# A change to a kernel

A Trainium2 kernel in raw Bass. Each change is traced through the code before it is run; then its result is given, and at the end why.

## The inputs

The reference program's inputs, by name, type and shape:

~~~text
L0_attn_x: float32 [4, 512, 256]
L0_attn_wq_codes: float32 [256, 2048]
L0_attn_wq_scales: float32 [8, 2048]
L0_attn_bq: float32 [2048]
L0_attn_wk_codes: float32 [256, 2048]
L0_attn_wk_scales: float32 [8, 2048]
L0_attn_bk: float32 [2048]
L0_attn_wv_codes: float32 [256, 2048]
L0_attn_wv_scales: float32 [8, 2048]
L0_attn_bv: float32 [2048]
L0_attn_wo_codes: float32 [2048, 256]
L0_attn_wo_scales: float32 [64, 256]
L0_attn_bo: float32 [256]
L0_ffn_W: float32 [256, 256]
L0_ffn_gate_w: float32 [8, 256]
L0_ffn_A: float32 [8, 16, 256]
L0_ffn_B: float32 [8, 256, 16]
L0_c: float32 [4, 256]
L0_wmod: float32 [256, 1536]
~~~

## The kernel

This version passes the check below. Parts that the changes do not touch are left out, as marked.

~~~python
import concourse.bass as bass
from concourse import mybir
from contextlib import ExitStack
def kernel_body(
    nc: bass.Bass,
    x: bass.AP,
    wq_codes: bass.AP,
    wq_scales: bass.AP,
    bq: bass.AP,
    wk_codes: bass.AP,
    wk_scales: bass.AP,
    bk: bass.AP,
# ... lines 13 to 25 left out
):
# ... lines 27 to 31 left out
    B, S, D = x.shape
    FEAT = wq_codes.shape[1]
    HD = 128
    P = 128
    PAIRS = FEAT // (2 * HD)
    PW = 2 * HD
    DC = D // P
    QT = S // P
# ... lines 40 to 42 left out
    SPP = SPB * B
    EXP, RANK = lora_a.shape[0], lora_a.shape[1]
    ER = EXP * RANK
    O = ffn_w.shape[0]
    LORA_ALPHA = 16.0
    EPS = 1e-5
    MODS = wmod.shape[1] // P
    SA, CA, GA, SB, CB, GB = (DC * i for i in range(6))
    NT = B * QT
    SCORE_SCALE = float(HD) ** -0.5
    assert D == 256 and S == 512 and ER == P and B == 4
    with ExitStack() as ctx:
        def sb(name, shape, dt=f32):
            return ctx.enter_context(nc.sbuf_tensor(name, shape, dt))
        def sem(name):
            return ctx.enter_context(nc.semaphore(name))
        ident = sb("ident", [P, P])
        x_nat = sb("x_nat", [P, NT, D])
        hT_hi = sb("hT_hi", [P, DC, B * S], f32r)
        hT_lo = sb("hT_lo", [P, DC, B * S], f32r)
# ... lines 63 to 75 stand in the diff
        v_lo = sb("v_lo", [P, 2, QT, PW], f32r)
        v32 = sb("v32", [P, 2, PW])
        prob = sb("prob", [P, QT, S])
        pT_hi = sb("pT_hi", [P, 2, QT, S], f32r)
        pT_lo = sb("pT_lo", [P, 2, QT, S], f32r)
        o_hi, o_lo = sb("o_hi", [P, S], f32r), sb("o_lo", [P, S], f32r)
        neg_max = sb("neg_max", [P, QT])
# ... lines 83 to 116 stand in the diff
        hot1 = sb("hot1", [P, QT, EXP])
# ... lines 118 to 125 stand in the diff
        score_ps = [bank("score0"), bank("score1")]
# ... lines 127 to 137 stand in the diff
        ln_step, ln_var, ln_rstd, z_ok = (sem(n) for n in ("ln_step", "ln_var", "ln_rstd", "z_ok"))
        h_tr, h_ev, h_hi, h_lo = (sem(n) for n in ("h_tr", "h_ev", "h_hi", "h_lo"))
        w_prod = {m: sem(f"w{m}_prod") for m in "qkvo"}
        wq_scaled = sem("wq_scaled")
        w_hi_ok = {m: sem(f"w{m}_hi_ok") for m in "qkvo"}
        w_ok = {m: sem(f"w{m}_ok") for m in "qkvo"}
        q_mm, q_hi_ok, q_ok = sem("q_mm"), sem("q_hi_ok"), sem("q_ok")
        k_mm, k_hi_ok, k_ok = sem("k_mm"), sem("k_hi_ok"), sem("k_ok")
        v_mm, v_hi_ok, v32_ok, v_ok = sem("v_mm"), sem("v_hi_ok"), sem("v32_ok"), sem("v_ok")
# ... lines 147 to 153 stand in the diff
        stored = [sem("stored0"), sem("stored1")]
# ... lines 155 to 160 stand in the diff
            return slice(b * S, (b + 1) * S)
        def ag_view(u):
            return (qv_ps, ky_ps)[u][:, 0:2 * (ER + EXP)].rearrange("p (t n) -> p t n", t=2)
# ... lines 164 to 177 stand in the diff
                    sp.dma_start(codes[m][:, :, :], rows[:, bass.ds(2 * p, 2), :]).then_inc(ld_w[m], 16)
# ... lines 179 to 185 left out
                for c in range(DC):
                    start = PW * p + c * NB * FEAT
                    src = bass.AP(SCALES[m].tensor, start, [[FEAT, NB], [0, BLK], [1, PW]])
# ... lines 189 to 202 stand in the diff
                    load_weights(m, p)
                sp.wait_ge(w_ok["o"], 2 * p)
                load_weights("o", p)
# ... lines 206 to 211 stand in the diff
                sp.dma_start(rows, res[:, i % 2]).then_inc(stored[i % 2], 16)
            for u in range(2):
                sp.wait_ge(stored[u], 16 * B)
        @block.gpsimd
        def _(pool):
            pool.memset(ident[:, :], 0.0).then_inc(ident_0, 1)
            pool.wait_ge(ident_0, 1)
            pool.affine_select(out=ident[:, :], in_=ident[:, :], compare_op=ALU.not_equal, fill=1.0,
                               base=0, pattern=[[-1, P]], channel_multiplier=1).then_inc(ident_ok, 1)
# ... lines 221 to 226 stand in the diff
                pool.tensor_tensor(rstd[:, par], var_eps[:, par], minus_half[:, :].to_broadcast([P, QT]),
                                   ALU.pow).then_inc(ln_rstd, 1)
# ... lines 229 to 235 left out
            def parts(m, p, j):
                if m == "v":
                    cut, done = (slice(None), slice(None), slice(None)), p
                elif m == "o":
                    cut, done = (slice(None), j, slice(None)), 2 * p + j
                else:
                    cut, done = (slice(None), slice(None), slice(j * HD, (j + 1) * HD)), 2 * p + j
                pool.wait_ge(w_prod[m], p + 1)
# ... lines 244 to 256 stand in the diff
                pool.tensor_tensor(v_lo[:, par, 2 * half:2 * half + 2, :], v32[:, :, :],
                                   v_hi[:, par, 2 * half:2 * half + 2, :].bitcast(f32), ALU.subtract).then_inc(v_ok, 1)
# ... lines 259 to 273 stand in the diff
                        if s < 6:
                            product("vqko"[s - 2], p + 1)
                        else:
                            pool.wait_ge(k_mm, n + 1)
                            parts("q", p + 1, s - 6)
                            parts("k", p + 1, s - 6)
                    if not (last and s >= SPP - SPB):
# ... lines 281 to 287 stand in the diff
            for b in range(B):
# ... lines 289 to 312 stand in the diff
                act.activation(q_hi[:, :], qv_ps[:, :], ACT.Identity, bias=bias_now[:, 0, j:j + 1]).then_inc(q_hi_ok, 1)
# ... lines 314 to 316 left out
            def v_high(count, par, half):
# ... lines 318 to 322 left out
                act.activation(v32[:, :, :], ps, ACT.Copy).then_inc(v32_ok, 1)
            def count_is_late(count):
                return not (isinstance(count, int) and count == 1)
# ... lines 326 to 335 stand in the diff
                    n = SPP * p + s
                    start, end = first and s == 0, last and s == SPP - 1
                    for i in range(QT):
                        act.wait_ge(max_ok, QT * n + i + 1)
                        if not start:
# ... lines 341 to 346 stand in the diff
                                       bias=bias_now[:, 2, (s - 1) % 2:(s - 1) % 2 + 1]).then_inc(o_hi_ok, 1)
                    def prob_high(i):
                        act.wait_ge(p_tr, QT * n + i + 1)
                        act.activation(pT_hi[:, s % 2, :, i * P:(i + 1) * P],
                                       tr_ps[i % 2][:, :].rearrange("p (k q) -> p k q", k=QT), ACT.Copy).then_inc(p_hi_ok, 1)
                    if s == 0 and not start:
                        act.wait_ge(o_hi_ok, n)
                    prob_high(0)
                    if s == 0:
                        act.activation(bias_now[:, 2], bias[:, 2, bass.ds(2 * p, 2)], ACT.Copy).then_inc(bias_ok, 1)
                        act.wait_ge(bias_ok, 2 * p + 2)
                    if not end:
                        q_high(n + 2, (s + 1) % 2)
                    prob_high(1)
# ... lines 361 to 366 stand in the diff
                            act.wait_ge(k_hi_ok, n + 2)
                        v_high(n + 3, (batch_of(s) + 1) % 2, s % 2)
                    if s == SPP - 2 and not last:
                        act.activation(bias_now[:, 0:2], bias[:, 0:2, bass.ds(2 * p + 2, 2)], ACT.Copy).then_inc(bias_ok, 1)
                        act.wait_ge(bias_ok, 2 * p + 3)
                    if s == 2 and not last:
                        scale_codes(p + 1)
            pair(0, first=True)
# ... lines 375 to 383 stand in the diff
                    if b >= 2:
                        act.wait_ge(f_mm, 2 * (b - 1))
                    act.activation(h2T[:, b % 2, c], tr_ps[c][:, :], ACT.Identity, bias=modT[:, SB + c, b:b + 1],
                                   scale=modT[:, CB + c, b:b + 1]).then_inc(z2_ev, 1)
                act.wait_ge(margin_ok, b + 1)
                act.activation(top[:, 4], top[:, 3], ACT.Exp).then_inc(e2_ok, 1)
                act.wait_ge(hw_tr, b + 1)
# ... lines 391 to 414 stand in the diff
                dve.wait_ge(ln_step, steps[0])
                for t in range(QT):
                    dve.bn_aggr(mv[:, par, t], stats[:, par, t]).then_inc(ln_step, 1)
# ... lines 418 to 434 stand in the diff
                link(dve.tensor_scalar(tmp[1], src, 0.0, 2.0, ALU.is_ge, ALU.mult))
# ... lines 436 to 459 stand in the diff
                                         op0=ALU.add, op1=ALU.subtract).then_inc(q_ok, 1)
# ... lines 461 to 468 left out
            def y_add(count, b, c, fresh):
                ps = (y_ps, ky_ps)[c]
                dve.wait_ge(y_mm, count)
                if fresh:
                    dve.tensor_copy(yT[:, c, tokens(b)], ps[:, :]).then_inc(y_ok, 1)
                else:
                    dve.tensor_tensor(yT[:, c, tokens(b)], ps[:, :], yT[:, c, tokens(b)], ALU.add).then_inc(y_ok, 1)
# ... lines 476 to 485 left out
            def pair(p, first=False, last=False):
# ... lines 487 to 492 stand in the diff
                                          negate=True).then_inc(max_ok, 1)
                    def inverse(i):
                        dve.wait_ge(exp_ok, QT * n + i + 1)
                        dve.reciprocal(inv_sum[:, i:i + 1], row_sum[:, i:i + 1]).then_inc(inv_ok, 1)
                    def prob_low(i):
                        dve.wait_ge(p_hi_ok, QT * n + i + 1)
                        dve.tensor_tensor(pT_lo[:, s % 2, :, i * P:(i + 1) * P],
# ... lines 500 to 505 stand in the diff
                    inverse(1)
# ... lines 507 to 512 stand in the diff
                    if not end:
                        q_low(n + 2, head_slice(p, s + 1))
                    prob_low(1)
                    if not end:
                        k_low(n + 2, head_slice(p, s + 1))
# ... lines 518 to 538 stand in the diff
                    t = b * QT + 2 * u
                    dve.tensor_tensor(x_nat[:, t:t + 2], score_ps[1][:, :].rearrange("p (t d) -> p t d", t=2),
                                      x_nat[:, t:t + 2], ALU.add).then_inc(x1_ok, 1)
# ... lines 542 to 547 stand in the diff
                chained[0] += 1
                ins.then_inc(router_step, 1)
# ... lines 550 to 583 left out
            def result(b):
                for u in range(2):
# ... lines 586 to 589 left out
                    dve.tensor_tensor(res[:, u], (o_ps, y_ps)[u][:, :].rearrange("p (t d) -> p t d", t=2),
# ... lines 591 to 597 stand in the diff
                router(b)
# ... lines 599 to 602 left out
        def _(pe):
            def three(dst, a, b_, first, last, group_check=True):
                (a_hi, a_lo), (b_hi, b_lo) = a, b_
                pe.matmul(dst, a_hi, b_hi, start=first, stop=False)
# ... lines 607 to 640 stand in the diff
                    ins = three(dst[:, :], (w_hi[m][cut], w_lo[m][cut]),
                                (hT_hi[:, c, tokens(b)], hT_lo[:, c, tokens(b)]), c == 0, c == DC - 1)
                return ins
            def project_v(b, half):
                for t in range(2):
                    first = b * S + (2 * half + t) * P
                    for c in range(DC):
                        cut = (slice(None), c, slice(first, first + P))
# ... lines 649 to 676 stand in the diff
                             kt == 0, kt == QT - 1)
# ... lines 678 to 680 left out
            def pair(p, first=False, last=False):
                for s in range(SPP):
# ... lines 683 to 690 left out
                    for i in range(QT):
# ... lines 692 to 696 left out
# ... lines 697 to 710 stand in the diff
                            ins = pe.transpose(tr_ps[i % 2][:, kt * P:(kt + 1) * P], prob[:, i, kt * P:(kt + 1) * P], ident[:, :])
                        ins.then_inc(p_tr, 1)
                    transpose_probs(0)
                    if not end:
                        if first:
                            pe.wait_ge(h_lo, DC * (batch_of(nxt) + 1 if nxt else B))
                        if s >= SPP - 1 or s == 0:
# ... lines 718 to 723 stand in the diff
                            pe.wait_ge(w_ok["k"], 2 * p + (3 if s else 2))
                        if not early:
                            pe.wait_ge(y_ok, DC * (n - 1))
# ... lines 727 to 736 left out
                    if not start:
# ... lines 738 to 740 left out
                        if not early:
                            pe.wait_ge(y_ok, DC * (n - 1) - 1)
                        out_project(0, prev % 2).then_inc(y_mm, 1)
# ... lines 744 to 751 stand in the diff
            pair(PAIRS - 1, last=True)
            N = SPP * PAIRS
            pe.wait_ge(p_ok, QT * N)
            pe.wait_ge(o_ok, N - 1)
# ... lines 756 to 765 stand in the diff
                        pe.wait_ge(x1_ok, 2 * b + u)
                    pe.wait_ge(yg_ok, DC * (b + 1))
                    for t in range(2):
                        for c in range(DC):
# ... lines 770 to 776 stand in the diff
# ... lines 777 to 830 left out
~~~

## The check

Each version is built for the chip and then run in the instruction-level simulator with its race detector on. The run must end, and the outputs must be finite and agree with the reference within bounds. A version can fail by a data race, a semaphore race, a deadlock, NaN or inf, wrong values, a read of memory that it has not written, or a refusal by the build. The simulator fills memory that was never written with NaN and refuses most reads of bytes that still belong to an earlier tile.

## Change 1, to the kernel above

~~~diff
--- before.py
+++ after.py
@@ -63,13 +63,13 @@
         hT32 = sb("hT32", [P, 2, S])
         z = sb("z", [P, 2, QT, D])
         yT = sb("yT", [P, DC, B * S])
-        wmod_sb = yT[:, :, :].rearrange("p c n -> p (c n)")[:, 0:DC * MODS * P].rearrange(
-            "p (c n) -> p c n", c=DC)
+        wmod_1 = yT[:, :, 0:(GA - SA) * P]
         w_hi = {m: sb(f"w{m}_hi", [P, 2, PW], f32r) for m in "qkvo"}
         w_lo = {m: sb(f"w{m}_lo", [P, 2, PW], f32r) for m in "qkvo"}
-        codes = {m: sb(f"w{m}_c", [P, 2, PW]) for m in "qkvo"}
-        scales = {m: sb(f"w{m}_s", [P, 2, PW]) for m in "qkvo"}
-        w32 = {m: sb(f"w{m}_32", [P, 2, PW]) for m in "qkvo"}
+        stage = sb("stage", [P, 12, 2 * PW])
+        def staged(i):
+            return {m: stage[:, i + 3 * "qkvo".index(m)].rearrange("p (c n) -> p c n", c=2) for m in "qkvo"}
+        codes, scales, w32 = staged(0), staged(1), staged(2)
         q_hi, q_lo = sb("q_hi", [P, S], f32r), sb("q_lo", [P, S], f32r)
         k_hi, k_lo = sb("k_hi", [P, S], f32r), sb("k_lo", [P, S], f32r)
         v_hi = sb("v_hi", [P, 2, QT, PW], f32r)
@@ -83,34 +83,38 @@
         row_sum = sb("row_sum", [P, QT])
         inv_sum = sb("inv_sum", [P, QT])
         NH = FEAT // P
-        VECS = 3 * NH + DC * B + DC
+        VECS = 3 * NH + DC
+        c_raw = sb("c_raw", [B * DC, P])
         vec_raw = sb("vec_raw", [VECS, P])
         vecT = sb("vecT", [P, VECS])
         bias = vecT[:, 0:3 * NH].rearrange("p (n h) -> p n h", n=3)
-        cT = vecT[:, 3 * NH:3 * NH + DC * B].rearrange("p (c b) -> p c b", c=DC)
-        bo_sb = vecT[:, 3 * NH + DC * B:VECS]
+        bo_sb = vecT[:, 3 * NH:VECS]
         bias_now = sb("bias_now", [P, 3, 2])
-        c_exp = sb("c_exp", [P, DC, B])
-        c_silu = sb("c_silu", [P, DC, B])
+        c_exp = sb("c_exp", [P, B * DC])
+        c_silu = sb("c_silu", [P, B * DC])
         modT = sb("modT", [P, MODS, B])
-        mod_t = sb("mod_t", [P, 2, DC, B])
         gb_row = sb("gb_row", [P, B, D])
         stats = sb("stats", [P, 2, QT, 6])
         mv = sb("mv", [P, 2, QT, 2])
         rstd = sb("rstd", [P, 2, QT])
         var_eps = sb("var_eps", [P, 2, QT])
         minus_half = sb("minus_half", [P, 1])
-        w_raw = prob[:, 0].rearrange("p (c d) -> p c d", c=O // P)
-        a_raw = prob[:, 1, 0:D]
-        g_raw = prob[0:EXP, 2, 0:D]
-        b_raw = prob[:, 3, 0:O].rearrange("p (c e r) -> p c e r", c=O // P, e=EXP)
+        MOD2 = (MODS - GA) * P
+        wmod_2 = stage[:, 0:4].rearrange("p i n -> p (i n)").rearrange("p (c n) -> p c n", c=DC)
+        w_raw = stage[:, 4].rearrange("p (c d) -> p c d", c=O // P)
+        a_raw = stage[:, 5, 0:D]
+        g_raw = stage[0:EXP, 5, D:2 * D]
+        b_raw = stage[:, 6, 0:O].rearrange("p (c e r) -> p c e r", c=O // P, e=EXP)
+        mod_row = stage[0:B, 7:9].rearrange("b i n -> b (i n)")
+        guard_t = stage[0:B, 9].rearrange("b (i n) -> b i n", i=2)
+        pick = stage[0:B, 10].rearrange("k (b n) -> k b n", b=B)
+        hw = stage[:, 4].rearrange("p (t n) -> p t n", n=ER)
+        hwT = stage[:, 5]
         wT = sb("wT", [P, DC, O])
         agT = sb("agT", [P, DC, ER + EXP])
         bT = sb("bT", [P, O])
         iota8 = sb("iota8", [P, QT, EXP])
         h2T = sb("h2T", [P, 2, DC, S])
-        c_wide = h2T[:, 0].rearrange("p c (b q) -> p c b q", b=B)
-        gb_t = h2T[:, :, :, :].rearrange("p i c s -> p (i c s)").rearrange("p (i b d) -> p i b d", i=2, b=B)
         logit = sb("logit", [P, QT, EXP])
         masked = sb("masked", [P, QT, EXP])
         cand = sb("cand", [P, QT, EXP])
@@ -118,8 +122,6 @@
         hot2 = sb("hot2", [P, QT, EXP])
         top = sb("top", [P, 8, QT])
         wmat = sb("wmat", [P, QT, EXP])
-        hw = w32["q"][:, :, :].rearrange("p c (t n) -> p (c t) n", n=ER)
-        hwT = w32["k"][:, :, :].rearrange("p c n -> p (c n)")
         res = hT32[:, :, :].rearrange("p i (t d) -> p i t d", t=2)
         def bank(name):
             return ctx.enter_context(nc.psum_tensor(name, [P, S], f32))
@@ -127,11 +129,13 @@
         tr_ps = [bank("tr0"), bank("tr1")]
         qv_ps, ky_ps, o_ps, y_ps = bank("qv"), bank("ky"), bank("o"), bank("y")
         ident_0, ident_ok, iota_ok, half_ok = (sem(n) for n in ("ident_0", "ident_ok", "iota_ok", "half_ok"))
-        ld_vec, vec_tr, vec_ok, ld_wmod, ld_ffn = (sem(n) for n in ("ld_vec", "vec_tr", "vec_ok", "ld_wmod", "ld_ffn"))
+        ld_c, c_tr, ld_vec, vec_tr, vec_ok, ld_wmod, ld_wmod2, ld_ffn = (
+            sem(n) for n in ("ld_c", "c_tr", "ld_vec", "vec_tr", "vec_ok", "ld_wmod", "ld_wmod2", "ld_ffn"))
         ld_x = [sem(f"ld_x{b}") for b in range(B)]
         ld_w = {m: sem(f"ld_w{m}") for m in "qkvo"}
-        c_exped, silu_step, mod_mm, mod_ev, mod_ok, gbb_mm, gbb_ok = (
-            sem(n) for n in ("c_exped", "silu_step", "mod_mm", "mod_ev", "mod_ok", "gbb_mm", "gbb_ok"))
+        c_exped, silu_step, mod_mm, mod_ok = (sem(n) for n in ("c_exped", "silu_step", "mod_mm", "mod_ok"))
+        mod2_mm, mod2_ev, pick_ok, ga_ok, gb_ok, mod2_tr, gbb_mm, gbb_ok = (
+            sem(n) for n in ("mod2_mm", "mod2_ev", "pick_ok", "ga_ok", "gb_ok", "mod2_tr", "gbb_mm", "gbb_ok"))
         silu_ok = sem("silu_ok")
         bias_ok = sem("bias_ok")
         ffn_tr, ffn_ev = sem("ffn_tr"), sem("ffn_ev")
@@ -147,7 +151,7 @@
         s_mm, max_ok, exp_ok, inv_ok, prob_ok = (sem(n) for n in ("s_mm", "max_ok", "exp_ok", "inv_ok", "prob_ok"))
         p_tr, p_hi_ok, p_ok = sem("p_tr"), sem("p_hi_ok"), sem("p_ok")
         o_mm, o_hi_ok, o_ok = sem("o_mm"), sem("o_hi_ok"), sem("o_ok")
-        y_mm, y_ok = sem("y_mm"), sem("y_ok")
+        y_zero, y_mm, y_ok = sem("y_zero"), sem("y_mm"), sem("y_ok")
         yg_ok, x1_tr, x1_ok, z2_tr, z2_ev = (sem(n) for n in ("yg_ok", "x1_tr", "x1_ok", "z2_tr", "z2_ev"))
         ag_mm, router_step, margin_ok, e2_ok, f_mm = (sem(n) for n in ("ag_mm", "router_step", "margin_ok", "e2_ok", "f_mm"))
         hw_ok, hw_tr, hwT_ok, res_t, res_ok = (sem(n) for n in ("hw_ok", "hw_tr", "hwT_ok", "res_t", "res_ok"))
@@ -155,6 +159,7 @@
         CODES = dict(q=wq_codes, k=wk_codes, v=wv_codes, o=wo_codes)
         SCALES = dict(q=wq_scales, k=wk_scales, v=wv_scales, o=wo_scales)
         LDW = 16 * 3
+        INPUT_AT = {1: 2, 3: 3}
         def batch_of(s):
             return (s % SPP) // SPB
         def tokens(b):
@@ -164,14 +169,10 @@
         block = ctx.enter_context(nc.Block())
         @block.sync
         def _(sp):
-            for i, vec in enumerate((bq, bk, bv)):
-                sp.dma_start(vec_raw[i * NH:(i + 1) * NH, :], vec.rearrange("(h p) -> h p", p=P)).then_inc(ld_vec, 16)
-            for c in range(DC):
-                at = 3 * NH + c * B
-                sp.dma_start(vec_raw[at:at + B, :], cond[:, c * P:(c + 1) * P]).then_inc(ld_vec, 16)
-            sp.dma_start(vec_raw[VECS - DC:VECS, :], bo.rearrange("(c p) -> c p", p=P)).then_inc(ld_vec, 16)
+            sp.dma_start(c_raw[:, :], cond.rearrange("b (c p) -> (b c) p", p=P)).then_inc(ld_c, 16)
             sp.dma_start(x_nat[:, 0:QT], x[0].rearrange("(t p) d -> p t d", p=P)).then_inc(ld_x[0], 16)
-            sp.dma_start(wmod_sb, wmod.rearrange("(c p) n -> p c n", p=P)).then_inc(ld_wmod, 16)
+            cols = wmod.rearrange("(c p) n -> p c n", p=P)
+            sp.dma_start(wmod_1, cols[:, :, 0:GA * P]).then_inc(ld_wmod, 16)
             def load_weights(m, p):
                 if m == "o":
                     rows = CODES[m].rearrange("(h p) d -> p h d", p=P)
@@ -189,14 +190,11 @@
                     sp.dma_start(scales[m][:, c], src).then_inc(ld_w[m], 16)
             for m in "qkv":
                 load_weights(m, 0)
+            for i, vec in enumerate((bq, bk, bv, bo)):
+                sp.dma_start(vec_raw[i * NH:min((i + 1) * NH, VECS), :], vec.rearrange("(h p) -> h p", p=P)).then_inc(ld_vec, 16)
             for b in range(1, B):
                 sp.dma_start(x_nat[:, b * QT:(b + 1) * QT], x[b].rearrange("(t p) d -> p t d", p=P)).then_inc(ld_x[b], 16)
             load_weights("o", 0)
-            sp.dma_start(w_raw[:, :, :], ffn_w.rearrange("(c p) d -> p c d", p=P)).then_inc(ld_ffn, 16)
-            sp.dma_start(a_raw[:, :], lora_a.rearrange("e r d -> (e r) d")).then_inc(ld_ffn, 16)
-            sp.dma_start(g_raw[:, :], gate_w).then_inc(ld_ffn, 16)
-            for c in range(O // P):
-                sp.dma_start(b_raw[:, c], lora_b[:, c * P:(c + 1) * P, :].rearrange("e p r -> p e r")).then_inc(ld_ffn, 16)
             def next_pair(p):
                 for m in "vqk":
                     sp.wait_ge(w_ok[m], (1 if m == "v" else 2) * p)
@@ -206,6 +204,14 @@
             next_pair(1)
             with sp.Fori(2, PAIRS) as p:
                 next_pair(p)
+            for m in "vqk":
+                sp.wait_ge(w_ok[m], (1 if m == "v" else 2) * PAIRS)
+            sp.dma_start(wmod_2, cols[:, :, GA * P:MODS * P]).then_inc(ld_wmod2, 16)
+            sp.dma_start(w_raw, ffn_w.rearrange("(c p) d -> p c d", p=P)).then_inc(ld_ffn, 16)
+            sp.dma_start(a_raw, lora_a.rearrange("e r d -> (e r) d")).then_inc(ld_ffn, 16)
+            sp.dma_start(g_raw, gate_w).then_inc(ld_ffn, 16)
+            for c in range(O // P):
+                sp.dma_start(b_raw[:, c], lora_b[:, c * P:(c + 1) * P, :].rearrange("e p r -> p e r")).then_inc(ld_ffn, 16)
             for i in range(2 * B):
                 sp.wait_ge(res_ok, i + 1)
                 rows = out[i // 2, (i % 2) * 2 * P:(i % 2 + 1) * 2 * P, :].rearrange("(t p) d -> p t d", p=P)
@@ -221,6 +227,7 @@
             pool.memset(minus_half[:, :], -0.5).then_inc(half_ok, 1)
             for e in range(EXP):
                 pool.memset(iota8[:, :, e:e + 1], float(e)).then_inc(iota_ok, 1)
+            pool.memset(yT[:, DC - 1, tokens(B - 1)], 0.0).then_inc(y_zero, 1)
             pool.wait_ge(half_ok, 1)
             def inverse_std(i, par):
                 pool.wait_ge(ln_var, i + 1)
@@ -244,13 +251,17 @@
                 pool.tensor_tensor(w_hi[m][cut], codes[m][cut], scales[m][cut], ALU.mult).then_inc(w_hi_ok[m], 1)
                 pool.wait_ge(w_hi_ok[m], done + 1)
                 pool.tensor_tensor(w_lo[m][cut], w32[m][cut], w_hi[m][cut].bitcast(f32), ALU.subtract).then_inc(w_ok[m], 1)
+            def input_lo(b):
+                for c in range(DC):
+                    pool.wait_ge(h_hi, DC * b + c + 1)
+                    pool.tensor_tensor(hT_lo[:, c, tokens(b)], hT32[:, c], hT_hi[:, c, tokens(b)].bitcast(f32),
+                                       ALU.subtract).then_inc(h_lo, 1)
             inverse_std(0, 0)
-            for m in "qkv":
+            for m in "qv":
                 product(m, 0)
                 for j in range(1 if m == "v" else 2):
                     parts(m, 0, j)
-            for b in range(1, B):
-                inverse_std(b, b % 2)
+            inverse_std(1, 1)
             def v_low(count, par, half):
                 pool.wait_ge(v_hi_ok, count)
                 pool.wait_ge(v32_ok, count)
@@ -259,15 +270,19 @@
             v_low(1, 0, 0)
             v_low(2, 0, 1)
             product("o", 0)
-            def pair(p, last=False):
+            def pair(p, first=False, last=False):
                 for s in range(SPP):
                     n = SPP * p + s
                     for i in range(QT):
                         pool.wait_ge(inv_ok, QT * n + i + 1)
                         pool.tensor_tensor(prob[:, i], prob[:, i], inv_sum[:, i:i + 1].to_broadcast([P, S]),
                                            ALU.mult).then_inc(prob_ok, 1)
+                    if first and s in INPUT_AT:
+                        inverse_std(INPUT_AT[s], INPUT_AT[s] % 2)
+                    if first and s - 1 in INPUT_AT:
+                        input_lo(INPUT_AT[s - 1])
                     if s < 2:
-                        if not (isinstance(p, int) and p == 0):
+                        if not first:
                             pool.wait_ge(y_mm, DC * (n - 1))
                         parts("o", p, s)
                     elif not last:
@@ -281,7 +296,7 @@
                         v_low(n + 3, (batch_of(s) + 1) % 2, s % 2)
                     if s == 5 and not last:
                         parts("v", p + 1, 0)
-            pair(0)
+            pair(0, first=True)
             with pool.Fori(1, PAIRS - 1) as p:
                 pair(p)
             pair(PAIRS - 1, last=True)
@@ -289,24 +304,28 @@
                 inverse_std(B + b, b % 2)
         @block.scalar
         def _(act):
-            act.wait_ge(vec_ok, 1)
-            act.activation(c_exp[:, :, :], cT[:, :, :], ACT.Exp, scale=-1.0).then_inc(c_exped, 1)
-            act.wait_ge(mod_mm, 1)
-            act.activation(modT[:, :, :], y_ps[:, 0:MODS * B].rearrange("p (j b) -> p j b", b=B), ACT.Copy).then_inc(mod_ev, 1)
+            act.wait_ge(c_tr, 1)
+            act.activation(c_exp[:, :], o_ps[:, 0:B * DC], ACT.Exp, scale=-1.0).then_inc(c_exped, 1)
             def scale_codes(p):
                 act.wait_ge(ld_w["q"], LDW * (p + 1))
                 act.activation(codes["q"][:, :, :], codes["q"][:, :, :], ACT.Copy, scale=SCORE_SCALE).then_inc(wq_scaled, 1)
             scale_codes(0)
+            act.wait_ge(mod_mm, 1)
+            act.activation(modT[:, SA:SA + DC], ky_ps[:, 0:DC * B].rearrange("p (j b) -> p j b", b=B), ACT.Copy).then_inc(mod_ok, 1)
+            act.activation(modT[:, CA:CA + DC], ky_ps[:, DC * B:2 * DC * B].rearrange("p (j b) -> p j b", b=B), ACT.Copy,
+                           bias=1.0).then_inc(mod_ok, 1)
+            act.wait_ge(mod_ok, 2)
+            def input_high(b, c, banks):
+                act.wait_ge(h_tr, DC * b + c + 1)
+                if b:
+                    act.wait_ge(h_lo, DC * (b - 1) + c + 1)
+                for dst, done in ((hT32[:, c], h_ev), (hT_hi[:, c, tokens(b)], h_hi)):
+                    act.activation(dst, banks[c][:, :], ACT.Identity, bias=modT[:, SA + c, b:b + 1],
+                                   scale=modT[:, CA + c, b:b + 1]).then_inc(done, 1)
+            for c in range(DC):
+                input_high(0, c, tr_ps)
             act.wait_ge(vec_ok, 2)
             act.activation(bias_now[:, 0:2], bias[:, 0:2, 0:2], ACT.Copy).then_inc(bias_ok, 1)
-            act.wait_ge(mod_ok, 1)
-            for i in range(B * DC):
-                b, c = i // DC, i % DC
-                act.wait_ge(h_tr, i + 1)
-                if i >= 2:
-                    act.wait_ge(h_lo, i - 1)
-                act.activation(hT32[:, i % 2], tr_ps[i % 2][:, :], ACT.Identity, bias=modT[:, SA + c, b:b + 1],
-                               scale=modT[:, CA + c, b:b + 1]).then_inc(h_ev, 1)
             act.wait_ge(bias_ok, 1)
             def q_high(count, j):
                 act.wait_ge(q_mm, count)
@@ -326,10 +345,6 @@
             q_high(1, 0)
             k_high(1, 0)
             v_high(1, 0, 0)
-            act.wait_ge(ffn_tr, 1)
-            act.activation(wT[:, :, :], score_ps[0][:, :].rearrange("p (c o) -> p c o", c=DC), ACT.Copy).then_inc(ffn_ev, 1)
-            act.activation(agT[:, :, :], score_ps[1][:, 0:DC * (ER + EXP)].rearrange("p (c o) -> p c o", c=DC), ACT.Copy).then_inc(ffn_ev, 1)
-            act.activation(bT[:, :], o_ps[:, 0:O], ACT.Copy).then_inc(ffn_ev, 1)
             v_high(2, 0, 1)
             def pair(p, first=False, last=False):
                 for s in range(SPP):
@@ -341,6 +356,11 @@
                             act.wait_ge(p_tr, QT * (n - 1) + i + 1)
                         act.activation(prob[:, i], score_ps[i % 2][:, :], ACT.Exp, bias=neg_max[:, i:i + 1],
                                        accum_out=row_sum[:, i:i + 1]).then_inc(exp_ok, 1)
+                        if first and s - 1 in INPUT_AT and i < DC:
+                            input_high(INPUT_AT[s - 1], i, tr_ps)
+                    if start:
+                        for c in range(DC):
+                            input_high(1, c, (o_ps, y_ps))
                     if not start:
                         act.wait_ge(o_mm, n)
                         act.activation(o_hi[:, :], o_ps[:, :], ACT.Identity,
@@ -361,6 +381,10 @@
                     if not end:
                         k_high(n + 2, (s + 1) % 2)
                     prob_high(2)
+                    if end:
+                        for i in range(2):
+                            act.wait_ge(mod2_mm, i + 1)
+                            act.activation(mod_row[:, i * S:(i + 1) * S], (qv_ps, ky_ps)[i][0:B, :], ACT.Copy).then_inc(mod2_ev, 1)
                     prob_high(3)
                     if not (last and s >= SPP - SPB):
                         if s == SPP - 2:
@@ -375,9 +399,22 @@
             with act.Fori(1, PAIRS - 1) as p:
                 pair(p)
             pair(PAIRS - 1, last=True)
+            act.wait_ge(mod2_tr, 1)
+            for k, add in ((GA, 0.0), (SB, 0.0), (CB, 1.0)):
+                at = (k - GA) * B
+                act.activation(modT[:, k:k + DC], qv_ps[:, at:at + DC * B].rearrange("p (j b) -> p j b", b=B), ACT.Copy,
+                               bias=add).then_inc(mod_ok, 1)
+            for i in range(2):
+                act.wait_ge(gbb_mm, i + 1)
+                act.activation(gb_row[:, 2 * i:2 * i + 2], score_ps[i][:, :].rearrange("p (b d) -> p b d", b=2), ACT.Copy).then_inc(gbb_ok, 1)
             act.wait_ge(o_mm, SPP * PAIRS)
             act.activation(o_hi[:, :], o_ps[:, :], ACT.Identity,
                            bias=bias_now[:, 2, 1:2]).then_inc(o_hi_ok, 1)
+            act.wait_ge(ffn_tr, 1)
+            act.activation(wT[:, :, :], tr_ps[0][:, :].rearrange("p (c o) -> p c o", c=DC), ACT.Copy).then_inc(ffn_ev, 1)
+            act.activation(agT[:, :, :], tr_ps[1][:, 0:DC * (ER + EXP)].rearrange("p (c o) -> p c o", c=DC), ACT.Copy).then_inc(ffn_ev, 1)
+            act.activation(bT[:, :], qv_ps[:, 0:O], ACT.Copy).then_inc(ffn_ev, 1)
+            act.wait_ge(mod_ok, 5)
             for b in range(B):
                 for c in range(DC):
                     act.wait_ge(z2_tr, DC * b + c + 1)
@@ -391,24 +428,18 @@
                 act.activation(hwT[:, :], score_ps[0][:, :], ACT.Copy).then_inc(hwT_ok, 1)
         @block.vector
         def _(dve):
-            dve.wait_ge(vec_tr, 1)
-            dve.tensor_copy(vecT[:, NH:VECS], o_ps[:, NH:VECS]).then_inc(vec_ok, 1)
-            dve.tensor_scalar(vecT[:, 0:NH], o_ps[:, 0:NH], SCORE_SCALE, None, ALU.mult).then_inc(vec_ok, 1)
             dve.wait_ge(c_exped, 1)
-            dve.tensor_scalar(c_exp[:, :, :], c_exp[:, :, :], 1.0, None, ALU.add).then_inc(silu_step, 1)
+            dve.tensor_scalar(c_exp[:, :], c_exp[:, :], 1.0, None, ALU.add).then_inc(silu_step, 1)
             dve.wait_ge(silu_step, 1)
-            dve.reciprocal(c_exp[:, :, :], c_exp[:, :, :]).then_inc(silu_step, 1)
+            dve.reciprocal(c_exp[:, :], c_exp[:, :]).then_inc(silu_step, 1)
             dve.wait_ge(silu_step, 2)
-            dve.tensor_tensor(c_silu[:, :, :], c_exp[:, :, :], cT[:, :, :], ALU.mult).then_inc(silu_ok, 1)
-            dve.wait_ge(silu_ok, 1)
-            dve.tensor_copy(c_wide[:, :, :, :].rearrange("p c b q -> p (c b) q"),
-                            c_silu[:, :, :].rearrange("p c b -> p (c b)").unsqueeze(2).to_broadcast([P, DC * B, P])).then_inc(silu_ok, 1)
+            dve.tensor_tensor(c_silu[:, :], c_exp[:, :], o_ps[:, 0:B * DC], ALU.mult).then_inc(silu_ok, 1)
             steps = [0]
             def link(ins):
                 steps[0] += 1
                 ins.then_inc(ln_step, 1)
                 dve.wait_ge(ln_step, steps[0])
-            def normalise(i, b, par):
+            def statistics(b, par):
                 for t in range(QT):
                     dve.bn_stats(stats[:, par, t], x_nat[:, b * QT + t]).then_inc(ln_step, 1)
                 steps[0] += QT
@@ -418,17 +449,16 @@
                 steps[0] += QT
                 dve.wait_ge(ln_step, steps[0])
                 dve.tensor_scalar(var_eps[:, par], mv[:, par, :, 1], EPS, None, ALU.add).then_inc(ln_var, 1)
+            def normalise(i, b, par):
                 dve.wait_ge(ln_rstd, i + 1)
                 for t in range(QT):
                     dve.tensor_scalar(z[:, par, t], x_nat[:, b * QT + t], mv[:, par, t, 0:1], rstd[:, par, t:t + 1],
                                       ALU.subtract, ALU.mult).then_inc(z_ok, 1)
-            def h_parts(i):
-                b, c = i // DC, i % DC
-                dve.wait_ge(h_ev, i + 1)
-                dve.tensor_copy(hT_hi[:, c, tokens(b)], hT32[:, i % 2]).then_inc(h_hi, 1)
-                dve.wait_ge(h_hi, i + 1)
-                dve.tensor_tensor(hT_lo[:, c, tokens(b)], hT32[:, i % 2], hT_hi[:, c, tokens(b)].bitcast(f32),
-                                  ALU.subtract).then_inc(h_lo, 1)
+            def input_lo(b):
+                for c in range(DC):
+                    dve.wait_ge(h_hi, DC * b + c + 1)
+                    dve.tensor_tensor(hT_lo[:, c, tokens(b)], hT32[:, c], hT_hi[:, c, tokens(b)].bitcast(f32),
+                                      ALU.subtract).then_inc(h_lo, 1)
             def magnitude_guard(dst, src, tmp, done):
                 link(dve.tensor_scalar(tmp[0], src, -1.0, None, ALU.mult))
                 link(dve.scalar_tensor_tensor(out=tmp[0], in0=tmp[0], scalar=0.25, in1=src, op0=ALU.max, op1=ALU.max))
@@ -436,24 +466,20 @@
                 dve.scalar_tensor_tensor(out=dst, in0=tmp[1], scalar=-1.0, in1=tmp[0], op0=ALU.add,
                                          op1=ALU.mult).then_inc(done, 1)
             dve.wait_ge(ld_x[0], 16)
+            statistics(0, 0)
             normalise(0, 0, 0)
-            dve.wait_ge(mod_ev, 1)
-            for k in (CA, CB):
-                link(dve.tensor_scalar(modT[:, k:k + DC], modT[:, k:k + DC], 1.0, None, ALU.add))
-            magnitude_guard(modT[:, GA:GA + DC], modT[:, GA:GA + DC], [mod_t[:, i] for i in range(2)], mod_ok)
-            h_parts(0)
-            h_parts(1)
-            dve.wait_ge(gbb_mm, 1)
-            link(dve.tensor_copy(gb_row[:, 0:2], qv_ps[:, :].rearrange("p (b d) -> p b d", b=2)))
-            link(dve.tensor_copy(gb_row[:, 2:4], ky_ps[:, :].rearrange("p (b d) -> p b d", b=2)))
-            magnitude_guard(gb_row[:, :, :], gb_row[:, :, :], [gb_t[:, i] for i in range(2)], gbb_ok)
-            for b in range(1, B):
-                dve.wait_ge(ld_x[b], 16)
-                if b >= 2:
-                    dve.wait_ge(h_tr, DC * (b - 1))
-                normalise(b, b, b % 2)
-                h_parts(DC * b)
-                h_parts(DC * b + 1)
+            dve.wait_ge(ld_w["k"], LDW)
+            wk = (codes["k"], scales["k"], w32["k"])
+            dve.tensor_tensor(wk[2], wk[0], wk[1], ALU.mult).then_inc(w_prod["k"], 1)
+            dve.tensor_tensor(w_hi["k"][:, :, :], wk[0], wk[1], ALU.mult).then_inc(w_hi_ok["k"], 2)
+            dve.wait_ge(w_prod["k"], 1)
+            dve.wait_ge(w_hi_ok["k"], 2)
+            dve.tensor_tensor(w_lo["k"][:, :, :], wk[2], w_hi["k"][:, :, :].bitcast(f32), ALU.subtract).then_inc(w_ok["k"], 2)
+            input_lo(0)
+            dve.wait_ge(vec_tr, 1)
+            dve.tensor_copy(vecT[:, NH:VECS], y_ps[:, NH:VECS]).then_inc(vec_ok, 1)
+            dve.tensor_scalar(vecT[:, 0:NH], y_ps[:, 0:NH], SCORE_SCALE, None, ALU.mult).then_inc(vec_ok, 1)
+            dve.wait_ge(vec_ok, 2)
             def q_low(count, head):
                 dve.wait_ge(q_hi_ok, count)
                 dve.scalar_tensor_tensor(out=q_lo[:, :], in0=qv_ps[:, :], scalar=bias[:, 0, head], in1=q_hi[:, :].bitcast(f32),
@@ -487,6 +513,9 @@
                 for s in range(SPP):
                     n = SPP * p + s
                     start, end = first and s == 0, last and s == SPP - 1
+                    if start:
+                        dve.wait_ge(ld_x[1], 16)
+                        statistics(1, 1)
                     def maximum(i):
                         dve.wait_ge(s_mm, QT * n + i + 1)
                         dve.tensor_reduce(neg_max[:, i:i + 1], score_ps[i % 2][:, :], AX.X, ALU.max,
@@ -500,6 +529,8 @@
                                           tr_ps[i % 2][:, :].rearrange("p (k q) -> p k q", k=QT),
                                           pT_hi[:, s % 2, :, i * P:(i + 1) * P].bitcast(f32), ALU.subtract).then_inc(p_ok, 1)
                     maximum(0)
+                    if not (first and s < 2):
+                        y_add(DC * (n - 1), batch_of(s - 2), 1, first and s % 2 == 0)
                     maximum(1)
                     inverse(0)
                     maximum(2)
@@ -507,6 +538,13 @@
                     maximum(3)
                     inverse(2)
                     inverse(3)
+                    if start:
+                        normalise(1, 1, 1)
+                        input_lo(1)
+                    if first and s in INPUT_AT:
+                        b = INPUT_AT[s]
+                        dve.wait_ge(ld_x[b], 16)
+                        statistics(b, b % 2)
                     if not start:
                         o_low(n, head_slice(p, s - 1))
                     prob_low(0)
@@ -518,21 +556,36 @@
                     prob_low(2)
                     prob_low(3)
                     if not start:
-                        for c in range(DC):
-                            y_add(DC * (n - 1) + c + 1, batch_of(s - 1), c, first and s % 2 == 1)
+                        y_add(DC * (n - 1) + 1, batch_of(s - 1), 0, first and s % 2 == 1)
+                    if first and s in INPUT_AT:
+                        b = INPUT_AT[s]
+                        normalise(b, b, b % 2)
             pair(0, first=True)
+            dve.wait_ge(y_zero, 1)
             with dve.Fori(1, PAIRS - 1) as p:
                 pair(p)
             pair(PAIRS - 1, last=True)
             N = SPP * PAIRS
+            y_add(DC * (N - 1), B - 1, 1, False)
+            dve.tensor_copy(pick, ident[0:B, 0:B].unsqueeze(2).to_broadcast([B, B, P])).then_inc(pick_ok, 1)
+            dve.wait_ge(mod2_ev, 2)
+            magnitude_guard(mod_row[:, 0:D], mod_row[:, 0:D], [guard_t[:, i] for i in range(2)], ga_ok)
+            dve.wait_ge(ga_ok, 1)
+            at = (GB - GA) * P
+            magnitude_guard(mod_row[:, at:at + D], mod_row[:, at:at + D], [guard_t[:, i] for i in range(2)], gb_ok)
+            def gated(b):
+                for c in range(DC):
+                    dve.tensor_scalar(yT[:, c, tokens(b)], yT[:, c, tokens(b)], bo_sb[:, c:c + 1],
+                                      modT[:, GA + c, b:b + 1], ALU.add, ALU.mult).then_inc(yg_ok, 1)
             o_low(N, slice(FEAT // P - 1, FEAT // P))
+            dve.wait_ge(mod_ok, 3)
+            dve.wait_ge(y_ok, DC * (N - 2))
+            for b in range(B - 1):
+                gated(b)
             for c in range(DC):
                 y_add(DC * (N - 1) + c + 1, B - 1, c, False)
             dve.wait_ge(y_ok, DC * N)
-            for b in range(B):
-                for c in range(DC):
-                    dve.tensor_scalar(yT[:, c, tokens(b)], yT[:, c, tokens(b)], bo_sb[:, c:c + 1],
-                                      modT[:, GA + c, b:b + 1], ALU.add, ALU.mult).then_inc(yg_ok, 1)
+            gated(B - 1)
             def ffn_input(b):
                 for u in range(2):
                     dve.wait_ge(x1_tr, 2 * b + u + 1)
@@ -542,6 +595,7 @@
                 dve.wait_ge(x1_ok, 2 * (b + 1))
                 if b >= 2:
                     dve.wait_ge(z2_tr, DC * (b - 1))
+                statistics(b, b % 2)
                 normalise(B + b, b, b % 2)
             chained = [0]
             def chain(ins):
@@ -591,7 +645,7 @@
                                       gb_row[:, b:b + 1].to_broadcast([P, 2, D]), ALU.mult).then_inc(res_t, 1)
                     dve.wait_ge(res_t, i + 1)
                     dve.tensor_tensor(res[:, u], res[:, u], x_nat[:, 2 * i:2 * i + 2], ALU.add).then_inc(res_ok, 1)
-            dve.wait_ge(gbb_ok, 1)
+            dve.wait_ge(gbb_ok, 2)
             dve.wait_ge(iota_ok, EXP)
             ffn_input(0)
             for b in range(B):
@@ -607,34 +661,25 @@
                 pe.matmul(dst, a_hi, b_lo, start=False, stop=False)
                 return pe.matmul(dst, a_lo, b_hi, start=False, stop=last)
             pe.wait_ge(ident_ok, 1)
-            pe.wait_ge(ld_vec, 16 * (3 + DC + 1))
-            pe.transpose(o_ps[:, 0:VECS], vec_raw[:, :], ident[0:VECS, 0:VECS]).then_inc(vec_tr, 1)
+            pe.wait_ge(ld_c, 16)
+            pe.transpose(o_ps[:, 0:B * DC], c_raw[:, :], ident[0:B * DC, 0:B * DC]).then_inc(c_tr, 1)
             pe.wait_ge(ld_wmod, 16)
-            pe.wait_ge(silu_ok, 2)
-            for j in range(MODS):
+            pe.wait_ge(silu_ok, 1)
+            silu = c_silu[:, :].rearrange("p (b c) -> p c b", c=DC)
+            for j in range(SA, GA):
                 for c in range(DC):
-                    ins = pe.matmul(y_ps[:, j * B:(j + 1) * B], wmod_sb[:, c, j * P:(j + 1) * P], c_silu[:, c],
+                    ins = pe.matmul(ky_ps[:, j * B:(j + 1) * B], wmod_1[:, c, j * P:(j + 1) * P], silu[:, c],
                                     start=(c == 0), stop=(c == DC - 1))
             ins.then_inc(mod_mm, 1)
-            def transpose_input(b):
+            def transpose_input(b, banks):
+                pe.wait_ge(z_ok, QT * (b + 1))
                 for c in range(DC):
-                    i = DC * b + c
-                    if c == 0:
-                        pe.wait_ge(z_ok, QT * (b + 1))
-                    if i >= 2:
-                        pe.wait_ge(h_ev, i - 1)
                     for t in range(QT):
-                        ins = pe.transpose(tr_ps[c][:, t * P:(t + 1) * P], z[:, b % 2, t, c * P:(c + 1) * P], ident[:, :])
+                        ins = pe.transpose(banks[c][:, t * P:(t + 1) * P], z[:, b % 2, t, c * P:(c + 1) * P], ident[:, :])
                     ins.then_inc(h_tr, 1)
-            transpose_input(0)
-            for b in range(B):
-                ps = (qv_ps, ky_ps)[b // 2]
-                for c in range(DC):
-                    ins = pe.matmul(ps[:, (b % 2) * D:(b % 2 + 1) * D], c_wide[:, c, b, :], wmod_sb[:, c, GB * P:GB * P + D],
-                                    start=(c == 0), stop=(c == DC - 1))
-            ins.then_inc(gbb_mm, 1)
-            for b in range(1, B):
-                transpose_input(b)
+            transpose_input(0, tr_ps)
+            pe.wait_ge(ld_vec, 16 * 4)
+            pe.transpose(y_ps[:, 0:VECS], vec_raw[:, :], ident[0:VECS, 0:VECS]).then_inc(vec_tr, 1)
             def project(dst, m, j, b):
                 for c in range(DC):
                     cut = (slice(None), c, slice(j * HD, (j + 1) * HD))
@@ -649,28 +694,17 @@
                         ins = three(qv_ps[:, t * PW:(t + 1) * PW], (hT_hi[cut], hT_lo[cut]),
                                     (w_hi["v"][:, c], w_lo["v"][:, c]), c == 0, c == DC - 1)
                 return ins
-            pe.wait_ge(gbb_ok, 1)
             pe.wait_ge(h_lo, DC)
             pe.wait_ge(w_ok["q"], 1)
             project(qv_ps, "q", 0, 0).then_inc(q_mm, 1)
             pe.wait_ge(w_ok["k"], 1)
+            pe.wait_ge(mod_ok, 2)
             project(ky_ps, "k", 0, 0).then_inc(k_mm, 1)
             pe.wait_ge(w_ok["v"], 1)
             pe.wait_ge(q_ok, 1)
             project_v(0, 0).then_inc(v_mm, 1)
-            pe.wait_ge(ld_ffn, 16 * (3 + O // P))
-            for c in range(DC):
-                for r in range(O // P):
-                    pe.transpose(score_ps[0][:, c * O + r * P:c * O + (r + 1) * P], w_raw[:, r, c * P:(c + 1) * P], ident[:, :])
-                at = c * (ER + EXP)
-                pe.transpose(score_ps[1][:, at:at + ER], a_raw[:, c * P:(c + 1) * P], ident[:, :])
-                pe.transpose(score_ps[1][:, at + ER:at + ER + EXP], g_raw[:, c * P:(c + 1) * P], ident[0:EXP, 0:EXP])
-            for r in range(O // P):
-                ins = pe.transpose(o_ps[:, r * P:(r + 1) * P], b_raw[:, r].rearrange("p e r -> p (e r)"), ident[:, :])
-            ins.then_inc(ffn_tr, 1)
             pe.wait_ge(v32_ok, 1)
             project_v(0, 1).then_inc(v_mm, 1)
-            pe.wait_ge(ffn_ev, 3)
             def weighted(par_step, vpar, j, kt):
                 cut = (slice(None), vpar, kt, slice(j * HD, (j + 1) * HD))
                 return three(o_ps[:, :], (v_hi[cut], v_lo[cut]), (pT_hi[:, par_step, kt], pT_lo[:, par_step, kt]),
@@ -697,14 +731,21 @@
                         if not start:
                             if i == 0:
                                 pe.wait_ge(p_ok, QT * n)
+                                if first and s == 1:
+                                    pe.wait_ge(h_hi, DC * 2)
                                 pe.wait_ge(v_ok, n + s % 2)
                                 if not early:
                                     pe.wait_ge(o_ok, n - 1)
                             ins = weighted((s - 1) % 2, batch_of(prev) % 2, prev % 2, i)
                             if i == QT - 1:
                                 ins.then_inc(o_mm, 1)
+                    if start:
+                        pe.wait_ge(vec_ok, 2)
+                        transpose_input(1, (o_ps, y_ps))
                     def transpose_probs(i):
                         pe.wait_ge(prob_ok, QT * n + i + 1)
+                        if first and s - 1 in INPUT_AT and i < DC:
+                            pe.wait_ge(h_hi, DC * INPUT_AT[s - 1] + i + 1)
                         if not (start and i < 2):
                             pe.wait_ge(p_ok, QT * n + i - 1)
                         for kt in range(QT):
@@ -718,6 +759,15 @@
                             pe.wait_ge(w_ok["q"], 2 * p + (3 if s else 2))
                         pe.wait_ge(v32_ok, n + 2)
                         project(qv_ps, "q", nxt % 2, batch_of(nxt)).then_inc(q_mm, 1)
+                    if end:
+                        pe.wait_ge(ld_wmod2, 16)
+                        pe.wait_ge(v32_ok, n + 1)
+                        pe.wait_ge(y_ok, DC * (n - 1))
+                        for i in range(2):
+                            for c in range(DC):
+                                ins = pe.matmul((qv_ps, ky_ps)[i][0:B, :], silu[:, c], wmod_2[:, c, i * S:(i + 1) * S],
+                                                start=(c == 0), stop=(c == DC - 1))
+                            ins.then_inc(mod2_mm, 1)
                     transpose_probs(1)
                     if not end:
                         if s >= SPP - 1 or s == 0:
@@ -744,8 +794,11 @@
                         if not end:
                             pe.wait_ge(k_ok, n + 2)
                         else:
-                            pe.wait_ge(y_ok, DC * (n - 1))
+                            pe.wait_ge(mod2_ev, 2)
                         out_project(1, prev % 2).then_inc(y_mm, 1)
+                    if first and s in INPUT_AT:
+                        pe.wait_ge(p_ok, QT * (n + 1))
+                        transpose_input(INPUT_AT[s], tr_ps)
             pair(0, first=True)
             with pe.Fori(1, PAIRS - 1) as p:
                 pair(p)
@@ -756,10 +809,34 @@
             for kt in range(QT):
                 ins = weighted((N - 1) % 2, (B - 1) % 2, 1, kt)
             ins.then_inc(o_mm, 1)
+            pe.wait_ge(ga_ok, 1)
+            for j in range(GB - GA):
+                ins = pe.transpose(qv_ps[:, j * B:(j + 1) * B], mod_row[:, j * P:(j + 1) * P], ident[0:B, 0:B])
+            ins.then_inc(mod2_tr, 1)
+            pe.wait_ge(gb_ok, 1)
+            pe.wait_ge(pick_ok, 1)
+            at = (GB - GA) * P
+            pe.wait_ge(exp_ok, QT * N)
+            for b in range(B):
+                ins = pe.matmul(score_ps[b // 2][:, (b % 2) * D:(b % 2 + 1) * D], pick[:, b], mod_row[:, at:at + D],
+                                start=True, stop=True)
+                if b % 2:
+                    ins.then_inc(gbb_mm, 1)
             pe.wait_ge(o_ok, N)
             pe.wait_ge(y_ok, DC * (N - 1))
             for c in range(DC):
                 out_project(c, 1).then_inc(y_mm, 1)
+            pe.wait_ge(ld_ffn, 16 * (3 + O // P))
+            pe.wait_ge(mod_ok, 5)
+            for c in range(DC):
+                for r in range(O // P):
+                    pe.transpose(tr_ps[0][:, c * O + r * P:c * O + (r + 1) * P], w_raw[:, r, c * P:(c + 1) * P], ident[:, :])
+                at = c * (ER + EXP)
+                pe.transpose(tr_ps[1][:, at:at + ER], a_raw[:, c * P:(c + 1) * P], ident[:, :])
+                pe.transpose(tr_ps[1][:, at + ER:at + ER + EXP], g_raw[:, c * P:(c + 1) * P], ident[0:EXP, 0:EXP])
+            for r in range(O // P):
+                ins = pe.transpose(qv_ps[:, r * P:(r + 1) * P], b_raw[:, r].rearrange("p e r -> p (e r)"), ident[:, :])
+            ins.then_inc(ffn_tr, 1)
             def rows_of_y(b):
                 for u in range(2):
                     if 2 * b + u >= 1:
@@ -770,7 +847,9 @@
                             first = b * S + (2 * u + t) * P
                             ins = pe.transpose(score_ps[1][:, t * D + c * P:t * D + (c + 1) * P], yT[:, c, first:first + P], ident[:, :])
                     ins.then_inc(x1_tr, 1)
+            pe.wait_ge(gbb_ok, 2)
             rows_of_y(0)
+            pe.wait_ge(ffn_ev, 3)
             for b in range(B):
                 pe.wait_ge(z_ok, QT * (B + b + 1))
                 for c in range(DC):
~~~

### Trace

1. Hunks in order.
 - SBUF: `wmod_1` aliases batch 0's columns of `yT`. `stage` (12 slots of 512 fp32) replaces codes, scales and w32. `prob` and `h2T` aliases move to `stage`; `c_raw` is new.
 - Semaphores: `ld_c`, `c_tr`, `ld_wmod2`, the mod2, pick and gate names, and `y_zero`. `INPUT_AT = {1: 2, 3: 3}`.
 - SP: smaller first loads; `wmod_2` and the FFN loads move to the tail.
 - Pool: memset of one `yT` block, `inverse_std` 2 and 3 and `input_lo` inside pair 0, k's first parts dropped.
 - ACT: modulation in two halves; `input_high` writes `hT32` and `hT_hi`.
 - DVE: statistics split off, k's first weights, `y_add` for c=1 one step late, guards in the tail.
 - PE: input transposes into tr, then o/y, then tr; mod2 matmuls in the end step; FFN transposes in the tail.

2. Stage map. Slot = i + 3*index: q 0-2, k 3-5, v 6-8, o 9-11. `wmod_2` takes 0-3 (2048 columns = 2 x 1024, and MODS - GA = 8 blocks of 128). `w_raw` takes 4, a/g 5, `b_raw` 6, `mod_row` 7-8, `guard_t` 9, `pick` 10. SP waits `w_ok` for v, q and k at PAIRS and 2*PAIRS before the first tail load, so 0-6 are free; 7-8 are written by ACT behind `ld_wmod2`. But does w_raw in slot 4 hit wmod_2? No, 0:4 stops at 3. Slots 9 and 10 are written by DVE after y_mm 2N-2, and that projection needed the last pair's o weights. Total bytes stay 24 KiB as before.

3. Start-up. `c_raw` [8,128] goes to `o_ps[:, 0:8]`, column b*DC+c. `silu` viewed "p (b c) -> p c b" gives [128,4] with stride 2, which matches. DVE's product has one PSUM input. `ky_ps` holds 4*4 = 16 columns, j*B+b; ACT copies SA from 0:8 and CA from 8:16 with bias 1.0. PE waits `mod_ok` 2 before k's projection into ky. `vec_raw` rows: the fourth load ends at min(4NH, 3NH+2), two rows, for NH at least 2. Four loads, wait 64.

4. k's first weights on DVE. `w_hi_ok["k"]` and `w_ok["k"]` rise by 2 at once. Pool's first k parts have done = 2 and wait 3, after their own increment. Can Pool's and DVE's increments mix? Pool's pair-1 product needs k's second load, SP issues it after w_ok["k"] >= 2, and DVE had waited for `w_prod` and `w_hi_ok` before that subtract. They are ordered. The Trainium skill says compute semaphores increment by 1 and does not say that 2 is refused; a small doubt stays.

5. Input batches 0 and 1. `input_high(0,c)` writes hT32[:,c], then hT_hi; `input_lo` waits only `h_hi`. Is hT32 landed? ScalarE is a strict FIFO by the Trainium skill's TensorE page. Completion order is a further step, and the printed code already leans on it: `project_v(0, 1)` waits `v32_ok` alone although the v_hi copy also reads qv. For batch 1, DVE does statistics, four maxima and four inverses, then waits ln_rstd 2. Pool reaches `inverse_std(1, 1)` after q and v weights and needs nothing later. PE waits z_ok 8 after the scores and fills o and y. o was read for silu (silu_ok), y for the vectors (vec_ok 2). ACT takes h_tr 3 and 4 after its exps, DVE then h_hi 3 and 4. No cycle.

6. Step s=1. PE writes o_ps only after `pe.wait_ge(h_hi, DC * 2)`, value 4, which covers ACT's reads of o and y; out_project(0) into y follows. DVE runs statistics(2,0); Pool gives ln_rstd 3 after its probs; DVE normalises into z[:,0] at the step's end. PE waits p_ok 8, then z_ok 12. DVE's y_add before normalise needs y_mm 1, issued earlier on PE. It closes without a cycle.

7. Step s=2. ACT after exp 0 waits h_tr 5 and h_lo 3, after exp 1 h_tr 6 and h_lo 4. Pool takes h_hi 5 and 6 after its probs. PE's transpose_probs(0) waits h_hi 5, (1) waits 6, so the tr banks are not overwritten early. Do DVE's h_lo increments 3, 4 precede Pool's 5? z_ok 12 came from DVE after them and leads to h_hi 5: ordered. s=3 and s=4 repeat this for batch 3: z[:,1], h_tr 7 and 8, h_lo 5 and 6.

8. Who else reads hT? Query and key projections wait `h_lo` DC*(batch_of(nxt)+1): s=1 waits 4, s=3 waits 6, s=5 waits 8. The v projection in step s reads batch batch_of(s)+1: s=0 batch 1, s=2 batch 2, s=4 batch 3. Formerly DVE finished every batch before `q_low(1)`, so any wait there was redundant; now it carries weight. For s=2, Pool's h_lo 5 and 6 follow its prob_ok, so prob_ok does not order them. The line that issues v in the pair lies in 727 to 736, left out. Its wait cannot be read; this stays open.

9. y order. Step n adds c=1 of step n-1 after maximum(0) (y_ok 2n-2) and c=0 at its end (2n-1). PE at n waits 2n-2 before ky and 2n-3 before y_ps: both reachable. Each next add of the same block waits a y_mm behind those waits, so the read-modify-write is ordered. First touches for c=1: s=2, 4, 6 fresh for batches 0, 1, 2; batch 3's first add is pair 1, s=0, with fresh False. It adds onto `pool.memset(yT[:, DC - 1, tokens(B - 1)], 0.0)`, and `dve.wait_ge(y_zero, 1)` stands before the loop. wmod_1 covers columns 0:512 only, so the memset does not touch it.

10. End step n=N-1. mod2 writes qv and ky rows 0:4. v32_ok N is the last v; y_ok 2N-4 frees ky. The last q projection, N, was read by q_low; scores of N-1 need q_lo, their wait is in left-out lines unchanged in purpose. out_project(1) waits mod2_ev 2. ACT evacuates between prob_high(2) and (3), and PE's transposes do not wait on it beforehand.

11. Tail. The extra y_add makes y_ok 2N-2 = DC*(N-1), as PE waits. gated(0..2) waits 2N-4, the last add of batch 2. Guards: ga_ok is waited before guard_t is reused. Transposes j 0..5 give GA, SB, CB; ACT raises mod_ok to 5. pick[k,b,n] = ident[k,b], so the matmul broadcasts row b; score banks wait exp_ok 4N, and rows_of_y waits gbb_ok 2. FFN transposes use tr0, tr1 and qv after p_ok 4N and mod_ok 5; PE waits ffn_ev 3 before tr is reused. ACT's order mod2_tr, gbb, o_hi, ffn_tr matches PE's. y_ok ends at (N-1)+(N-2)+1+2 = 2N.

12. Weighing. No printed line gives a certain fault. The riskiest new access is the late first accumulation into batch 3, c=1, closed by the memset with `y_zero`. The open one is the v projection's h_lo wait, which would be a race if missing. The h_lo waits kept on the query side suggest waits written for inputs that arrive late. Forecast: the version should pass, with a data race as the main alternative.

Verdict before the run: it passes the check (chance of passing: 73 in 100).

### Result

The version passed the check.

## Why change 1 passed

A near version read memory that it had not written, or went out of bounds:

~~~text
RuntimeError: Attempt to read data for sbuf tensor yT (id: 12) accessed memory that's uninitialized
~~~

From that version to this one:

~~~diff
--- before.py
+++ after.py
@@ -152,5 +152,5 @@
         p_tr, p_hi_ok, p_ok = sem("p_tr"), sem("p_hi_ok"), sem("p_ok")
         o_mm, o_hi_ok, o_ok = sem("o_mm"), sem("o_hi_ok"), sem("o_ok")
-        y_mm, y_ok = sem("y_mm"), sem("y_ok")
+        y_zero, y_mm, y_ok = sem("y_zero"), sem("y_mm"), sem("y_ok")
         yg_ok, x1_tr, x1_ok, z2_tr, z2_ev = (sem(n) for n in ("yg_ok", "x1_tr", "x1_ok", "z2_tr", "z2_ev"))
         ag_mm, router_step, margin_ok, e2_ok, f_mm = (sem(n) for n in ("ag_mm", "router_step", "margin_ok", "e2_ok", "f_mm"))
@@ -228,4 +228,5 @@
             for e in range(EXP):
                 pool.memset(iota8[:, :, e:e + 1], float(e)).then_inc(iota_ok, 1)
+            pool.memset(yT[:, DC - 1, tokens(B - 1)], 0.0).then_inc(y_zero, 1)
             pool.wait_ge(half_ok, 1)
             def inverse_std(i, par):
@@ -561,4 +562,5 @@
                         normalise(b, b, b % 2)
             pair(0, first=True)
+            dve.wait_ge(y_zero, 1)
             with dve.Fori(1, PAIRS - 1) as p:
                 pair(p)
~~~

The easiest place to break was the late accumulation of `ky_ps`. The add for c=1 now runs one step later, as `y_add(DC * (n - 1), batch_of(s - 2), 1, first and s % 2 == 0)`. In pair 0 its fresh copies fall at s=2, 4 and 6, for batches 0, 1 and 2. Batch 3's first c=1 add slips to pair 1, s=0, where `first` is False, so `y_add` takes its `ALU.add` branch and reads `yT`.

Nothing else writes that block first, since `wmod_1` covers only columns 0 to 511 of each c. `pool.memset(yT[:, DC - 1, tokens(B - 1)], 0.0)` supplies the zeros, and `dve.wait_ge(y_zero, 1)` before the loop orders them ahead of the add.

The near version lacks the semaphore, the memset and the wait, and its run stopped on an uninitialized read of `yT`. The message names the tensor but not the instruction or block; the pair 1, s=0 add is the likely reader.

In the kernel before the change, both adds of a step ran together with fresh `first and s % 2 == 1`, so s=7 of pair 0 copied both blocks of batch 3.

The deciding rule, that a read such as this add's needs an earlier write of those bytes, comes from the check and the message.

On a chip. No chip run of this version is shown, and a pass in the simulator leaves that open.

The trace in hindsight. The forecast was right. Step 9 decided it: it counted the fresh copies at s=2, 4, 6, found batch 3's first c=1 add in pair 1 with fresh False, and closed it with the memset and `y_zero`. Recounted: `y_ok` reaches 2n-2 and 2n-1 in step n and ends at 2N.

The pass settles step 4's doubt whether the build accepts increments of 2. Step 8 left open the v projection's wait for `h_lo`, in left-out lines; the race detector reported nothing there. Step 5's reading of the v_hi copy and step 10's wait on `q_lo` also rested on left-out lines.

To carry over. When an accumulation is moved one step later across an unrolled first pair into a loop body, recount which step makes each block's first touch, and find the write that precedes any first touch that now adds instead of copying.
